# A change to a kernel

A Trainium2 kernel in raw Bass for eight cores. Each change is traced through the code before it is run; then its result is given, and at the end why.

## The inputs

From the reference program:

~~~python
kernel_name = 'mk_decoder_preln_d1_seqx_r8_e34ec3'
~~~

The reference program's inputs, by name, type and shape, before any split over the cores:

~~~text
x: float32 [16, 128, 256]
ctx_512: float32 [16, 128, 64]
L0_attn_W_qkv: float32 [256, 3072]
L0_attn_W_out: float32 [2048, 256]
L0_attn_s: float32 [1, 8, 4]
L0_xattn_Wq: float32 [2048, 256]
L0_xattn_w_kc_q: float32 [16, 128, 192]
L0_xattn_w_kc_kv: float32 [16, 128, 64]
L0_xattn_W_qr: float32 [16, 192, 64]
L0_xattn_W_kr: float32 [16, 64, 64]
L0_xattn_Wo: float32 [256, 2048]
L0_ffn_router_w: float32 [8, 256]
L0_ffn_norm_w: float32 [256]
L0_ffn_gate_w: float32 [8, 256, 128]
L0_ffn_up_w: float32 [8, 256, 128]
L0_ffn_down_w: float32 [8, 128, 256]
~~~

## The kernel

This version passes the check below. Parts that the changes do not touch are left out, as marked.

~~~python
import numpy as np
import concourse.bass as bass
from concourse import mybir
from contextlib import ExitStack
F32 = mybir.dt.float32
F32R = mybir.dt.float32r
I32 = mybir.dt.int32
ALU = mybir.AluOpType
ACT = mybir.ActivationFunctionType
AX = mybir.AxisListType
NCORES = 8
BATCHES = 16
NB = BATCHES // NCORES
P = 128
D = 256
DC = D // P
HD = 64
# ... lines 18 to 20 left out
SU, CU = 4, 2
SELF = NB * SU
UNITS = SELF + NB * CU
NSTAGE = 3
ROOT_MAGIC = 0x5f3759df
ALSO_TIMES = [HD ** -0.5, -1.0, 0.5]
RSTEPS = 8
WARM = (14, 10)
PROJ = ["k", "q0", "q1", "q2", "q3", "v"]
ROPED = ["k", "q0", "q1", "q2", "q3"]
NPROJ, NROPE = len(PROJ), len(ROPED)
# ... lines 32 to 39 stand in the diff
def self_inputs(n):
    b, u = divmod(n, SU)
    own = lambda *what: [(b, w) for w in what]
# ... lines 43 to 57 stand in the diff
    _qk = [(_w, _b) for _b, _w in _turned] + ([("ln", 1)] if _n == 0 else [])
    _weights = [("p0", _n - 2), ("p1", _n - 2)] if _n >= 2 else []
    TURNS += _weights + _qk if _n == 3 else _qk + _weights
    TURNS += {5: [("kv", 0)], 7: [("ln", 2)], 8: [("kv", 1)]}.get(_n, [])
    _banks = [("proj", _b, PROJ.index(_w)) for _b, _w in _made]
    BANKS += _banks[:1] + MID.get(_n, []) + EARLY.get(_n, []) + _banks[1:] + LATE.get(_n, [])
TURNS += [("p0", 8), ("p1", 8), ("ln", 3), ("p0", 9), ("p1", 9), ("p0", 10), ("p1", 10), ("p0", 11), ("p1", 11),
          ("h", 0), ("h", 1), ("h", 2), ("h", 3)]
BANKS += [("n", 3), ("cq", 3), ("gate", 0), ("up", 0), ("gate", 2), ("up", 2)]
def decoder_layer(nc, x, ctx, wqkv, wout, sink, wqr_t, wkr_t, wkcq_t, wq, wkckv, wo_t, router, norm_w,
                  experts, ident, mask, rope, rope_c, tri, out):
    with ExitStack() as stack:
        def sb(name, shape, dt=F32):
            return stack.enter_context(nc.sbuf_tensor(name, shape, dt))
        def sem(name):
            return stack.enter_context(nc.semaphore(name))
# ... lines 74 to 77 left out
        stage = [sb(f"stage{i}", [P, 1024]) for i in range(NSTAGE)]
        big_w = [sb(f"big_w_{x}", [P, 6144], F32R) for x in ("hi", "lo")]
        wqkv_sb = [w[:].rearrange("p (s c n) -> p s c n", s=NPROJ, c=DC) for w in big_w]
# ... lines 81 to 85 left out
        wkr_sb = sb("wkr_sb", [P, 8, 2 * HD])
        wkckv_sb = over("wkckv_sb", [P, 16, HD], F32, "wkr_sb", 0)
        wkcq_sb = sb("wkcq_sb", [96, 2, 16, P])
        wo_sb = over("wo_sb", [P, 16, D], F32, "wkcq_sb", 0)
# ... lines 90 to 99 left out
        rope_c_sb = sb("rope_c_sb", [P, 2, HD])
        router_sb = sb("router_sb", [P, DC, 8])
        norm_sb = sb("norm_sb", [P, DC])
        router_f = sb("router_f", [P, DC, 8])
        router_w = [sb(f"router_w_{x}", [P, DC, 8], F32R) for x in ("hi", "lo")]
        tri_sb = sb("tri_sb", [P, 8, 8])
# ... lines 106 to 109 left out
        xn_whole = sb("xn_whole", [P, DC, P])
        xn_tf = [over(f"xn_tf{i}", [P, DC, P], F32, f"xn_t{i}_hi", 0) for i in range(2)]
# ... lines 112 to 119 left out
        k_t = [sb(f"k_t{i}", [P, SU, P]) for i in range(2)]
        v_n = [sb(f"v_n{i}", [P, 8, HD]) for i in range(2)]
        ctx_sb = sb("ctx_sb", [P, NB, HD])
        ctx_cos = sb("ctx_cos", [P, NB, HD])
        latents = sb("latents", [P, NB, 2, HD])
        roped = [sb(f"roped{i}", [P, 8, 4, 16]) for i in range(3)]
        fold_b = [over("fold_b0", [P, 512], F32, "xn", 0), over("fold_b1", [P, 512], F32, "roped1", 0)]
        rot = [sb(f"rot{i}", [P, 2, 8, 2, 16]) for i in range(2)]
# ... lines 128 to 134 left out
        flat_probs = [r[:].rearrange("p a b -> p (a b)")[:, 0:1024] for r in rows]
        gate_t = [flat_probs[i][:, 0:512] for i in range(2)]
        gate_s = [flat_probs[i][:, 512:1024] for i in range(2)]
        hidden = [flat_probs[2][:, i * 512:(i + 1) * 512] for i in range(2)]
        up_w = [flat_probs[3][:, i * 512:(i + 1) * 512] for i in range(2)]
# ... lines 140 to 150 left out
        ld_x, ld_const, ld_ident, ld_ctx = sem("ld_x"), sem("ld_const"), sem("ld_ident"), sem("ld_ctx")
        ld_rope = sem("ld_rope")
        ld_stage = [sem(f"ld_stage{i}") for i in range(NSTAGE)]
        ld_early = [sem(f"ld_early{i}") for i in range(NPROJ - NSTAGE)]
        ld_wkcq = [sem(f"ld_wkcq{v}") for v in range(2)]
        ld_wq = [sem(f"ld_wq{half}") for half in range(2)]
        ld_wqr, ld_wkr, ld_wo, ld_wkckv = [sem(f"ld_{x}") for x in ("wqr", "wkr", "wo", "wkckv")]
        ld_ffn = sem("ld_ffn")
        stored = sem("stored")
        w_hi, qkv_lo, qkv_lo_pool, wout_lo, expert_lo = [
# ... lines 161 to 167 stand in the diff
        zeroed = sem("zeroed")
        sink_ready = sem("sink_ready")
        scored, peaked, exped = sem("scored"), sem("peaked"), sem("exped")
        inv_ready, normed, last_normed = [sem(x) for x in ("inv_ready", "normed", "last_normed")]
        p_turned, p_t0_ready, p_t1_ready = sem("p_turned"), sem("p_t0_ready"), sem("p_t1_ready")
        pv_done, o_hi, o_ready, o_used = sem("pv_done"), sem("o_hi"), sem("o_ready"), sem("o_used")
        g_done, g_out, b_done, b_out = sem("fold_g_done"), sem("fold_g_out"), sem("fold_b_done"), sem("fold_b_out")
        at_done, at_out = sem("fold_at_done"), sem("fold_at_out")
        a_done, a_out = sem("fold_a_done"), sem("fold_a_out")
        n_done, n_hi, n_out = sem("fold_n_done"), sem("fold_n_hi"), sem("fold_n_out")
        kv_part, kv_copied, kv_turned, kv_ready = [sem(f"kv_{x}") for x in ("part", "copied", "turned", "ready")]
        cq_done, cq_ready = sem("cq_done"), sem("cq_ready")
        rw_ready, logit_done, logit_read = sem("rw_ready"), sem("logit_done"), sem("logit_read")
        r_step, r_arg_ready, r_exped, r_ready = sem("r_step"), sem("r_arg_ready"), sem("r_exped"), sem("r_ready")
        gate_done, up_done, up_read = sem("gate_done"), sem("up_done"), sem("up_read")
        gate_tanh, silu_ready, gates_weighed = sem("gate_tanh"), sem("silu_ready"), sem("gates_weighed")
        hidden_first, hidden_ready = sem("hidden_first"), sem("hidden_ready")
        h_turned, h_t_hi, h_t_ready = sem("h_turned"), sem("h_t_hi"), sem("h_t_ready")
        down_done, y_added = sem("down_done"), sem("y_added")
        def flat(t):
# ... lines 188 to 194 stand in the diff
                return [flat(w)[:, (k - SPLIT_OUT) * 1024:(k - SPLIT_OUT + 1) * 1024] for w in wout_sb]
            k = k if k < SPLIT_OUT else EXPERT_ORDER[k - SPLIT_FFN]
            return [w[:, k * 1024:(k + 1) * 1024] for w in big_w]
        def split_lo(k):
            if k < SPLIT_OUT:
                return (qkv_lo_pool, POOL_SPLITS.index(k) + 1) if k in POOL_SPLITS else \
                    (qkv_lo, VECTOR_SPLITS.index(k) + 1)
            return (wout_lo, k - SPLIT_OUT + 1) if k < SPLIT_FFN else (expert_lo, k - SPLIT_FFN + 1)
        def turn_bank(*item):
            return turn_ps[TURNS.index(item) % 2]
        def proj_bank(*item):
            return proj_ps[BANKS.index(item) % 2]
        def wait_turn_bank(pe, *item):
            i = TURNS.index(item) - 2
# ... lines 209 to 211 left out
            if kind == "ln":
                pe.wait_ge(xn_t_ready, which + 1)
            elif kind == "k":
                pe.wait_ge(k_ready, which + 1)
            elif kind[0] == "q":
                pe.wait_ge(q_ready, SU * which + int(kind[1]) + 1)
# ... lines 218 to 225 left out
        def wait_proj_bank(pe, *item):
            i = BANKS.index(item) - 2
# ... lines 228 to 232 left out
            elif kind == "proj":
                pe.wait_ge(rot_done, NROPE * BANKS[i][1] + which + 1)
            else:
                free = {"g": g_out, "b": b_out, "at": at_out, "a": a_out, "n": n_out, "cq": cq_ready,
# ... lines 237 to 248 left out
        def norm_bank(k):
            return turn_bank("ln", k)[:, 0:D] if k < 2 * NB else y_ps[:, D:2 * D]
        def queries_of(n):
            return q_t[n % 2]
        def last_of_batch(n):
            return n in (SU - 1, SELF - 1, SELF + CU - 1, UNITS - 1)
# ... lines 255 to 261 left out
            return n + 1 if halves_of(n) == 1 else UNITS - CU + 2 * (n - UNITS + CU) + half + 1
        def heads_in(n, half):
            return slice(0, 8) if halves_of(n) == 1 else slice(4 * half, 4 * half + 4)
        def batch_of(n):
            return n // SU if n < SELF else (n - SELF) // CU
        def nothing():
            pass
        block = stack.enter_context(nc.Block())
        @block.sync
        def _(sp):
# ... lines 272 to 278 stand in the diff
            def load_expert(i):
                load_chunk(SPLIT_FFN + i, experts[:, EXPERT_ORDER[i]])
            sp.dma_start(X[:], x.rearrange("b s d -> s b d")).then_inc(ld_x, 16)
            sp.dma_start(ident_sb[:], ident).then_inc(ld_ident, 16)
            load_chunk(0, wqkv[:, 0])
            sp.dma_start(rope_sb[:], rope).then_inc(ld_rope, 16)
            load_chunk(1, wqkv[:, 1])
            sp.dma_start(mask_sb[:], mask).then_inc(ld_const, 16)
            sp.dma_start(sink_sb[:], sink.partition_broadcast(P)).then_inc(ld_const, 16)
            load_chunk(2, wqkv[:, 2])
            for k in range(3, NPROJ):
# ... lines 290 to 303 stand in the diff
            sp.wait_ge(g_done, 2)
            sp.dma_start(wo_sb[:], wo_t).then_inc(ld_wo, 16)
            load_expert(0)
            sp.wait_ge(projected, NPROJ + PROJ.index("q2") + 1)
            sp.dma_start(wq_sb[:, 8:16], wq[:, 8:16]).then_inc(ld_wq[1], 16)
            load_expert(1)
            sp.wait_ge(b_done, 2)
            sp.dma_start(wkckv_sb[:], wkckv).then_inc(ld_wkckv, 16)
            for i in range(2, 6):
                load_expert(i)
            for b in range(NB):
                sp.wait_ge(y_added, b + 1)
                sp.dma_start(out[b], X[:, b, :]).then_inc(stored, 16)
            sp.wait_ge(stored, 16 * NB)
        @block.tensor
        def _(pe):
            def turn(dst, src):
                return nc.tensor.transpose(dst, src, ident_sb[:])
            def accumulate(ps, pairs, start, stop, left_lo, between=nothing, right_lo=None):
                for i, (left, right) in enumerate(pairs):
                    nc.tensor.matmul(ps, left[0], right[0], start=start and i == 0, stop=False)
                    if right_lo is None:
                        nc.tensor.matmul(ps, left[0], right[1], start=False, stop=False)
                if right_lo is not None:
                    pe.wait_ge(*right_lo)
# ... lines 329 to 335 left out
            def turn_norm(k):
                pe.wait_ge(xn_ready, k + 1)
                if k < 2 * NB:
                    wait_turn_bank(pe, "ln", k)
                else:
                    pe.wait_ge(x_added, k - NB + 1)
                ps = norm_bank(k)
                for c in range(DC):
                    last = turn(ps[:, c * P:(c + 1) * P], xn[k % 2][:, c * P:(c + 1) * P])
                last.then_inc(ln_turned, 1)
# ... lines 346 to 353 stand in the diff
                    for c in range(DC):
                        last = nc.tensor.matmul(proj_bank("proj", b, seq)[:], xn_whole[:, c, :], chunk[:, c, :],
# ... lines 356 to 370 stand in the diff
                ps = turn_bank(what, b)
                src = roped[ROPE_BUF[what]][:].rearrange("p a b c -> p (a b c)")
                for m in range(4):
                    last = turn(ps[:, m * P:(m + 1) * P], src[:, m * P:(m + 1) * P])
                last.then_inc(qk_turned, 1)
            def scores(n):
                b, u = batch_of(n), n % SU if n < SELF else 0
                if n < SELF:
                    pe.wait_ge(q_ready, n + 1)
                    if u == 0:
# ... lines 381 to 414 left out
            def weigh_values(n):
# ... lines 416 to 419 left out
                for j in range(2):
                    values = (v_n[n // SU][:, 2 * (n % SU) + j, :] if n < SELF else latents[:, batch_of(n), 0, :])
# ... lines 422 to 424 left out
            def project_out(n):
                w = n % SU if n < SELF else (n - SELF) % CU
                weights = wout_sb if n < SELF else fold_n
                if n < SU:
# ... lines 429 to 432 left out
                if first_of_batch(n) and n:
                    pe.wait_ge(x_added, n // SU if n < SELF else NB + (n - SELF) // CU)
# ... lines 435 to 442 left out
            def fold_queries(v):
                wait_proj_bank(pe, "g", v)
                pe.wait_ge(ld_wqr, 16)
                pe.wait_ge(ld_wkcq[v], 16)
                for m in range(4):
                    for c in range(2):
                        for j in range(2):
                            h = head(4 * v + m, j)
                            last = nc.tensor.matmul(proj_bank("g", v)[j * HD:(j + 1) * HD, m * P:(m + 1) * P],
                                                    wqr_sb[:, c, h, :], wkcq_sb[:, c, h, :],
                                                    start=(c == 0), stop=(c == 1))
                last.then_inc(g_done, 1)
            def fold_keys(v):
                wait_proj_bank(pe, "b", v)
                pe.wait_ge(g_out, v + 1)
                pe.wait_ge(ld_wkr, 16)
                for m in range(4):
                    last = nc.tensor.matmul(proj_bank("b", v)[:, m * P:(m + 1) * P], fold_g[v][:, m * P:(m + 1) * P],
                                            wkr_sb[:, 4 * v + m, :], start=True, stop=True)
                last.then_inc(b_done, 1)
            def fold_inputs(t):
                wait_proj_bank(pe, "at", t)
                pe.wait_ge(b_out, t // 2 + 1)
                pe.wait_ge(ld_wq[t // 2], 16)
                for i in range(2):
                    for j in range(2):
                        cols = slice(((2 * t + i) % 4) * P + j * HD, ((2 * t + i) % 4) * P + (j + 1) * HD)
                        last = nc.tensor.matmul(proj_bank("at", t)[j * HD:(j + 1) * HD, i * D:(i + 1) * D],
# ... lines 471 to 491 left out
            def latent_queries(i):
                b, u = divmod(i, CU)
                if u == 0:
                    pe.wait_ge(xn_t_ready, NB + b + 1)
# ... lines 496 to 500 left out
                for m in range(4):
                    for c in range(DC):
                        last = nc.tensor.matmul(latent_query_bank(i)[:, m * P:(m + 1) * P],
                                                fold_a[:, c, 4 * u + m, :], xn_tf[b][:, c, :],
# ... lines 505 to 510 left out
            fill = {"g": fold_queries, "b": fold_keys, "at": fold_inputs, "a": turn_inputs, "n": fold_outputs,
                    "cq": latent_queries}
            def logits(b):
                pe.wait_ge(xn_t_ready, 2 * NB + b + 1)
                pe.wait_ge(rw_ready, 4)
                accumulate(y_ps[:, 0:8],
                           [([t[:, c, :] for t in xn_t[b]], [w[:, c, :] for w in router_w]) for c in range(DC)],
                           True, True, (xn_t_ready, 2 * NB + b + 1)).then_inc(logit_done, 1)
            def experts_gate(b, half):
                i, cols = 2 * b + half, slice(half * 512, (half + 1) * 512)
# ... lines 521 to 527 stand in the diff
                else:
                    pe.wait_ge(silu_ready, i - 1)
                accumulate(gate_bank(i)[:],
                           [([t[:, c, :] for t in xn_t[b]], [w[:, c, cols] for w in gate_sb]) for c in range(DC)],
                           True, True, (xn_t_ready, 2 * NB + b + 1)).then_inc(gate_done, 1)
            def experts_up(b, half):
                i, cols = 2 * b + half, slice(half * 512, (half + 1) * 512)
                if i == 0:
                    pe.wait_ge(expert_lo, 6)
                if half == 0:
# ... lines 538 to 542 left out
                accumulate(up_bank(i)[:],
                           [([t[:, c, :] for t in xn_t[b]], [w[:, c, cols] for w in up_sb]) for c in range(DC)],
                           True, True, (xn_t_ready, 2 * NB + b + 1)).then_inc(up_done, 1)
# ... lines 546 to 572 left out
            project(0, "q0")
            turn_qk(0, "k")
            project(0, "q1")
            turn_qk(0, "q0")
            for n in range(10):
# ... lines 578 to 589 left out
                if n >= 2:
                    turn_weights(n - 2, MID.get(n, ()) if n < 9 else ())
# ... lines 592 to 609 left out
                for piece, i in LATE.get(n, ()):
# ... lines 611 to 654 left out
        def _(dve):
# ... lines 656 to 662 left out
            def inverse_root(dst, width):
                var, half, guess, fix = [r[:, 0:width] for r in root]
                nc.vector.tensor_scalar(half, var, -0.5, None, ALU.mult)
                yield from then(nc.vector.tensor_scalar(guess.bitcast(I32), var.bitcast(I32), -0.5,
                                                        float(ROOT_MAGIC), ALU.mult, ALU.add))
                for i in range(3):
# ... lines 669 to 673 left out
                    yield from then(nc.vector.scalar_tensor_tensor(
                        out=dst if i == 2 else guess, in0=fix, scalar=1.5, in1=guess, op0=ALU.add, op1=ALU.mult))
            def statistics(k, b):
                nc.vector.bn_stats(ln_st[:, k, :], X[:, b, :]).then_inc(stats, 1)
            def center_tokens(k, b, scale=None):
                if k >= 2:
                    dve.wait_ge(ln_turned, k - 1)
# ... lines 681 to 687 left out
            def first_norms():
# ... lines 689 to 696 left out
                yield from then(nc.vector.tensor_scalar(root[0][:], ln_mv[:, 0:NB, 1], LN_EPS, None, ALU.add))
                yield from inverse_root(ln_rs[0][:, :, 0], NB)
                also(0, slice(0, NB))
            def residual_and_norm(i):
                b, part = i % NB, 1 + i // NB
                k = NB + i
                dve.wait_ge(o_used, (SU * (i + 1)) if i < NB else SELF + CU * (i - NB + 1))
                nc.vector.tensor_tensor(X[:, b, :], y_ps[:, 0:D], X[:, b, :], ALU.add).then_inc(x_added, 1)
# ... lines 705 to 712 left out
                own, rms = root[0][:, 0:1], root[0][:, 1:2]
                yield from then(nc.vector.tensor_scalar(own, ln_mv[:, k, 1:2], LN_EPS, None, ALU.add))
                if part == 2:
                    yield from then(nc.vector.reciprocal(rms, own))
                    nc.vector.tensor_scalar(ln_square[:, b:b + 1], rms, 2.0, None, ALU.mult)
                    yield from then(nc.vector.tensor_scalar(rms, rms, ln_mv[:, k, 1:2], RMS_EPS, ALU.mult, ALU.add))
# ... lines 719 to 730 left out
            def steps_of(chain, count):
                return [lambda: next(chain, None)] * count
            def low_half(dst, whole, hi):
                return nc.vector.tensor_tensor(dst, whole, hi.bitcast(F32), ALU.subtract)
            def split(k):
                dve.wait_ge(w_hi, k + 1)
                hi, lo = split_place(k)
                low_half(lo, landing(k)[0], hi).then_inc(split_lo(k)[0], 1)
            def take_tokens(k, hi_too=False):
                hi, lo = xn_t[k % 2]
# ... lines 741 to 747 stand in the diff
                i = b * NROPE + r
                src = proj_bank("proj", b, seq)[:].rearrange("p (h t a d) -> p h t a d", t=2, a=2, d=16)[:, :, :, 0, :]
                dve.wait_ge(plain_out, i + 1)
                if i >= 2:
                    dve.wait_ge(roped_done, i - 1)
                for x in range(2):
                    last = nc.vector.scalar_tensor_tensor(
# ... lines 755 to 766 stand in the diff
                elif not scaled_here(1, b):
                    dve.wait_ge(scale_ready, b + 2)
                for half in range(2):
                    dve.wait_ge(scored, 2 * n + half + 1)
                    nc.vector.memset(gate_keeper[:, 2 * buf + half:2 * buf + half + 1], 0.0)
                    for i in range(4):
                        h = 4 * half + i
                        last = nc.vector.tensor_tensor_reduce(
                            out=rows[buf][:, h, 1:P + 1], in0=score_ps[half][:, i * P:(i + 1) * P],
                            in1=(mask_sb if masked else no_mask)[:],
                            scale=-1.0 if masked or scaled_here(1, b) else ln_also[1][:, b:b + 1],
                            scalar=rows[buf][:, h, P + 1:P + 2] if masked else -MASKED,
                            op0=ALU.add, op1=ALU.min, accum_out=neg_peak[:, buf, h:h + 1])
# ... lines 780 to 803 left out
            def take_heads(n):
                dve.wait_ge(o_hi, n + 1)
                hi, lo = head_out[n % 2]
                low_half(flat(lo), pv_ps[:], flat(hi)).then_inc(o_ready, 1)
            def fold_b_out(v):
                dve.wait_ge(b_done, v + 1)
                if v == 0:
                    dve.wait_ge(ln_turned, NB)
                else:
                    dve.wait_ge(qk_turned, NROPE + ROPED.index("q0") + 1)
# ... lines 814 to 819 left out
            def fold_n_out(t):
                dve.wait_ge(n_hi, t + 1)
                hi, lo = [flat(w)[:, t * 512:(t + 1) * 512] for w in fold_n]
                low_half(lo, proj_bank("n", t)[:], hi).then_inc(n_out, 1)
            def router_weights():
                dve.wait_ge(ld_ffn, 16 * 3)
                for c in range(DC):
                    nc.vector.tensor_scalar(router_f[:, c, :], router_sb[:, c, :], norm_sb[:, c:c + 1], None,
# ... lines 828 to 832 left out
            def router(b):
# ... lines 834 to 846 left out
                own = r_log[:, :, None].to_broadcast([P, 8, 8])
                nc.vector.tensor_tensor(r_gt[:], other, own, ALU.is_gt)
                yield from step(nc.vector.tensor_tensor(r_eq[:], other, own, ALU.is_equal))
                yield from step(nc.vector.tensor_tensor(r_eq[:], r_eq[:], tri_sb[:], ALU.mult))
                yield from step(nc.vector.tensor_tensor(r_gt[:], r_gt[:], r_eq[:], ALU.add))
# ... lines 852 to 864 left out
            def gate_silu(b, half):
# ... lines 866 to 869 left out
                nc.vector.scalar_tensor_tensor(out=gate_s[half], in0=gate_t[half], scalar=1.0,
                                               in1=gate_bank(i)[:], op0=ALU.add, op1=ALU.mult)\
# ... lines 872 to 886 left out
                nc.vector.tensor_tensor(by_expert, by_expert, r_cw[1][:, 4:8][:, :, None].to_broadcast([P, 4, P]),
                                        ALU.mult).then_inc(gates_weighed, 1)
            def take_hidden(b, half):
                dve.wait_ge(h_t_hi, 2 * b + half + 1)
                hi, lo = hidden_t[half]
                low_half(flat(lo), turn_bank("h", 2 * b + half)[:], flat(hi)).then_inc(h_t_ready, 1)
            def expert_residual(b):
                dve.wait_ge(down_done, 2 * b + 2)
                nc.vector.tensor_tensor(X[:, b, :], (pv_ps, y_ps)[b][:, 0:D], X[:, b, :], ALU.add)\
                    .then_inc(y_added, 1)
# ... lines 897 to 917 stand in the diff
                    inverse_sums(n - 1)
                if n == 3:
                    take_heads(0)
                if n == 0:
                    take_tokens(1)
                if n >= 2 and n not in (3, 7, 9):
                    take_weights(n - 2)
                for b, what in rotated:
                    rotate(b, what)
                if n == 3:
# ... lines 928 to 931 left out
                for piece, i in MID.get(n, []) + EARLY.get(n, []):
                    if piece in fold_out and n not in (7, 9):
                        fold_out[piece](i)
                for piece, i in LATE.get(n, []):
# ... lines 936 to 946 left out
            norm_2, router_0 = residual_and_norm(2), router(0)
            inverse_sums(10)
            peaks(11, [nothing] * 4 + [lambda: inverse_sums(10, 1)] + steps_of(norm_2, 3))
            weave(norm_2, nothing, lambda: inverse_sums(11), lambda: take_weights(10, both=True),
                  lambda: inverse_sums(11, 1), normalise_last, lambda: take_tokens(4, hi_too=True),
# ... lines 952 to 954 left out
            weave(residual_and_norm(3), *[nothing] * 6, lambda: gate_silu(0, 1), nothing, lambda: take_tokens(5))
            take_hidden(0, 0)
            weave(router(1))
# ... lines 958 to 965 left out
            take_hidden(1, 1)
            expert_residual(1)
        @block.scalar
        def _(act):
            def split(k):
                place, loaded = landing(k)
                act.wait_ge(*loaded)
                if k >= SPLIT_FFN:
                    act.wait_ge(projected, NB * NPROJ)
# ... lines 975 to 982 stand in the diff
                        .then_inc(xn_t_hi, 1)
            def take_plain(b, what):
                seq = PROJ.index(what)
                act.wait_ge(projected, b * NPROJ + seq + 1)
                act.wait_ge(scale_ready, 1)
                ps = proj_bank("proj", b, seq)
                scale = proj_scale(b, what)
                if what == "v":
                    nc.scalar.activation(v_n[b][:].rearrange("p a b -> p (a b)"), ps[:], ACT.Copy, scale=scale)\
                        .then_inc(v_out, 1)
                    return
                if b * NROPE + ROPE_BEFORE[what] >= 0:
                    act.wait_ge(qk_turned, b * NROPE + ROPE_BEFORE[what] + 1)
                dst = roped[ROPE_BUF[what]][:].rearrange("p h (t a) d -> p h t a d", a=2)[:, :, :, 1, :]
                src = ps[:].rearrange("p (h t a d) -> p h t a d", t=2, a=2, d=16)[:, :, :, 1, :]
                nc.scalar.activation(dst, src, ACT.Copy, scale=scale).then_inc(plain_out, 1)
            def take_qk(b, what):
                act.wait_ge(qk_turned, b * NROPE + ROPED.index(what) + 1)
                ps = turn_bank(what, b)
                if what == "k":
                    nc.scalar.activation(flat(k_t[b]), ps[:], ACT.Copy).then_inc(k_ready, 1)
                else:
                    n = b * SU + int(what[1])
                    if n >= 2:
                        act.wait_ge(scored, 2 * n - 2)
                    nc.scalar.activation(flat(q_t[n % 2]), ps[:], ACT.Copy).then_inc(q_ready, 1)
            def take_latents(b):
                act.wait_ge(kv_turned, b + 1)
                act.wait_ge(scored, 2 * SU * (b + 1))
                nc.scalar.activation(k_t[b][:, 0, :], turn_bank("kv", b)[:, 0:P], ACT.Copy).then_inc(kv_ready, 1)
            def take_latent_queries(i):
                act.wait_ge(cq_done, i + 1)
                act.wait_ge(scored, 2 * (SELF + i) - 2)
                nc.scalar.activation(flat(queries_of(SELF + i)), latent_query_bank(i)[:], ACT.Copy)\
# ... lines 1017 to 1030 left out
            def take_weights(n, both=False):
                if n:
                    act.wait_ge(pv_done, n)
                if both:
                    act.wait_ge(p_turned, 2 * n + 1)
                    nc.scalar.activation(probs_t[0][:], turn_bank("p0", n)[:], ACT.Copy).then_inc(p_t0_ready, 1)
                act.wait_ge(p_turned, 2 * n + 2)
                nc.scalar.activation(probs_t[1][:], turn_bank("p1", n)[:], ACT.Copy).then_inc(p_t1_ready, 1)
            def take_heads(n):
# ... lines 1040 to 1042 left out
                nc.scalar.activation(flat(head_out[n % 2][0]), pv_ps[:], ACT.Copy).then_inc(o_hi, 1)
            def fold_g_out(v):
                act.wait_ge(g_done, v + 1)
                nc.scalar.activation(fold_g[v][:], proj_bank("g", v)[:], ACT.Copy).then_inc(g_out, 1)
            def fold_at_out(t):
# ... lines 1048 to 1052 left out
                nc.scalar.activation(fold_at[t % 2][:], proj_bank("at", t)[:], ACT.Copy).then_inc(at_out, 1)
            def fold_a_out(t):
                act.wait_ge(a_done, t + 1)
                nc.scalar.activation(fold_a[:, :, 2 * t:2 * t + 2, :],
                                     proj_bank("a", t)[:].rearrange("p (c i k) -> p c i k", c=DC, i=2), ACT.Copy)\
                    .then_inc(a_out, 1)
            def fold_n_out(t):
                act.wait_ge(n_done, t + 1)
                act.wait_ge(o_used, SU + t // 2 + 1)
                nc.scalar.activation(flat(fold_n[0])[:, t * 512:(t + 1) * 512], proj_bank("n", t)[:], ACT.Copy)\
# ... lines 1063 to 1073 left out
            def scale_up(b, half):
# ... lines 1075 to 1081 left out
                for e in range(4):
                    cols = slice(e * P, (e + 1) * P)
                    last = nc.scalar.activation(up_w[half][:, cols], up_bank(i)[:, cols], ACT.Copy,
                                                scale=r_cw[b][:, 4 * half + e:4 * half + e + 1])
                last.then_inc(up_read, 1)
            def take_hidden(b, half):
                i = 2 * b + half
                act.wait_ge(h_turned, i + 1)
                if b:
                    act.wait_ge(down_done, i - 1)
# ... lines 1092 to 1099 stand in the diff
            split(1)
            take_plain(0, "q0")
            take_qk(0, "k")
            split(2)
# ... lines 1104 to 1116 stand in the diff
                        take_plain(b, what)
                    for piece, i in MID.get(n, ()):
                        if piece == "at":
                            fold_at_out(i)
                    if n >= 2 and n not in (3, 7, 9):
                        take_weights(n - 2)
                    if n == 9:
                        take_heads(7)
                        fold_n_out(2)
                    if n == 7:
                        take_latent_queries(1)
                    for piece, i in EARLY.get(n, ()):
                        if piece == "at":
# ... lines 1130 to 1132 left out
                if n == 0:
                    take_tokens(1)
# ... lines 1135 to 1138 left out
                if n == 7:
                    take_tokens(2)
# ... lines 1141 to 1148 left out
                for piece, i in (MID.get(n, []) if n == SELF else []) + LATE.get(n, []):
                    if piece in fold_out:
                        fold_out[piece](i)
                if n in OUT_STEP:
                    split(SPLIT_OUT + OUT_STEP[n])
                for i in EXPERT_STEP.get(n, ()):
                    split(SPLIT_FFN + i)
            take_weights(8, both=True)
            take_tokens(3)
# ... lines 1158 to 1160 left out
            split(SPLIT_FFN + 4)
            take_latent_queries(2)
            split(SPLIT_FFN + 5)
# ... lines 1164 to 1173 left out
            take_tokens(5)
# ... lines 1175 to 1184 left out
        def _(pool):
# ... lines 1186 to 1195 left out
            def add_rotated(b, what):
                i = b * NROPE + ROPED.index(what)
                pool.wait_ge(rot_done, i + 1)
                dst = roped[ROPE_BUF[what]][:].rearrange("p h (t a) d -> p h t a d", a=2)[:, :, :, 0, :]
                for t in range(2):
                    last = nc.gpsimd.tensor_tensor(dst[:, :, t, :], rot[i % 2][:, 0, :, t, :],
                                                   rot[i % 2][:, 1, :, 1 - t, :], ALU.add)
                last.then_inc(roped_done, 1)
            def split(k):
                pool.wait_ge(w_hi, k + 1)
                if k >= SPLIT_FFN and EXPERT_ORDER[k - SPLIT_FFN] < 4:
                    pool.wait_ge(at_done, 4)
                hi, lo = split_place(k)
                nc.gpsimd.tensor_tensor(lo, landing(k)[0], hi.bitcast(F32), ALU.subtract)\
                    .then_inc(split_lo(k)[0], 1)
            def place_sinks(u):
# ... lines 1212 to 1218 stand in the diff
            def gate_times_up(half):
                pool.wait_ge(silu_ready, half + 1)
                pool.wait_ge(up_read, half + 1)
                nc.gpsimd.tensor_tensor(hidden[half], gate_s[half], up_w[half], ALU.mult).then_inc(hidden_first, 1)
            def rotate_latents():
                pool.wait_ge(ld_ctx, 16 * 2)
                half = HD // 2
                nc.gpsimd.tensor_tensor(ctx_cos[:], ctx_sb[:], rope_c_sb[:, 0][:, None].to_broadcast([P, NB, HD]),
                                        ALU.mult).then_inc(kv_part, 1)
                pool.wait_ge(kv_part, 1)
                nc.gpsimd.tensor_tensor(ctx_sb[:], ctx_sb[:], rope_c_sb[:, 1][:, None].to_broadcast([P, NB, HD]),
                                        ALU.mult).then_inc(kv_part, 1)
                pool.wait_ge(kv_part, 2)
                for side in range(2):
                    nc.gpsimd.tensor_tensor(latents[:, :, side, 0:half], ctx_cos[:, :, 0:half], ctx_sb[:, :, half:HD],
                                            ALU.add)
                    last = nc.gpsimd.tensor_tensor(latents[:, :, side, half:HD], ctx_cos[:, :, half:HD],
# ... lines 1236 to 1252 stand in the diff
                    split(SPLIT_OUT + OUT_STEP[n])
                if n == 4:
                    rotate_latents()
                for i in EXPERT_STEP.get(n, ()):
                    split(SPLIT_FFN + i)
            normalise(11)
            for half in range(2):
                gate_times_up(half)
def _rope_tables():
    inv = np.power(np.float32(1.0 / 1024.0), np.linspace(0.0, 1.0, 16, dtype=np.float32)).astype(np.float32)
# ... lines 1263 to 1271 left out
def _layouts(x, ctx_512, L0_attn_W_qkv, L0_attn_W_out, L0_attn_s, L0_xattn_Wq, L0_xattn_w_kc_q,
# ... lines 1273 to 1279 left out
    wqkv = banks.reshape(DC, P, NPROJ, 512).transpose(1, 2, 0, 3).reshape(P, NPROJ, 1024)
    wout = L0_attn_W_out.reshape(4, 2, 4, HD, D).transpose(0, 2, 1, 3, 4).reshape(2048, D)
    sink = L0_attn_s.reshape(4, 2, 4).transpose(0, 2, 1).reshape(32)
    rope, rope_c = _rope_tables()
# ... lines 1284 to 1296 left out
    tri = np.broadcast_to((pos[None, :8] < pos[:8, None]).astype(np.float32), (P, 8, 8))
    return dict(
        x=x, ctx=ctx_512, wqkv=wqkv, wout=rows(wout).reshape(P, 4, 1024), sink=sink, wqr_t=wqr,
        wkr_t=wkr, wkcq_t=wkcq, wq=rows(L0_xattn_Wq),
        wkckv=L0_xattn_w_kc_kv.transpose(1, 0, 2), wo_t=rows(L0_xattn_Wo.T),
        router=rows(L0_ffn_router_w.T), norm_w=rows(L0_ffn_norm_w), experts=experts,
        ident=np.eye(P, dtype=np.float32), mask=mask, rope=rope, rope_c=rope_c, tri=tri)
def kernel(**inputs):
# ... lines 1305 to 1309 left out
    split = {"x", "ctx"}
    arrays, args = [{} for _ in range(NCORES)], {}
    for name, a in laid_out.items():
        shares = a.reshape(NCORES, NB, *a.shape[1:]) if name in split else [a] * NCORES
# ... lines 1314 to 1321 left out
~~~

## The check

Each version is built for the chip and then run in the instruction-level simulator with its race detector on. The run must end, and the outputs must be finite and agree with the reference within bounds. A version can fail by a data race, a semaphore race, a deadlock, NaN or inf, wrong values, a read of memory that it has not written, or a refusal by the build. The simulator fills memory that was never written with NaN and refuses most reads of bytes that still belong to an earlier tile. The race detector takes semaphore waits and drains, with what follows from them, as order. Queue order serves between TensorE's matmuls and transposes, except in the row-tile case below; on another engine it does not order a compute instruction's write after an earlier compute instruction's read, whatever the distance. It also counts as data races, when nothing orders them, two engines on one PSUM bank and 32-partition quadrant, reads included; two matmuls from different row tiles of one tiling mode into one bank and quadrant; and two Pool instructions in which different Q7 cores both read or both write the same 16 partitions, the cores being counted from each operand's start partition. A wait on an engine's compute instruction covers its earlier compute instructions. Most reads of SBUF or PSUM bytes last written under another tensor's name are refused, padding included.

## Change 1, to the kernel above

~~~diff
--- before.py
+++ after.py
@@ -32,8 +32,7 @@
 ROPE_BUF = {"k": 0, "q0": 1, "q1": 2, "q2": 0, "q3": 2}
 ROPE_BEFORE = {"k": 3 - NROPE, "q0": 1 - NROPE, "q1": 4 - NROPE, "q2": 0, "q3": 2}
 SPLIT_OUT, SPLIT_FFN, NSPLIT = 6, 10, 16
-POOL_SPLITS, VECTOR_SPLITS = [1, 5], [0, 2, 3, 4]
-WHOLE = 3
+POOL_SPLITS, VECTOR_SPLITS = [0, 1, 2], [3, 4, 5]
 EXPERT_ORDER = [4, 5, 0, 1, 2, 3]
 OUT_STEP = {0: 0, 1: 1, 3: 2, 4: 3}
 EXPERT_STEP = {5: [0], 6: [1], 7: [2], 8: [3], 10: [4, 5]}
@@ -43,15 +42,15 @@
     next_ = lambda *what: [(b + 1, w) for w in what if b + 1 < NB]
     if n >= SELF:
         return [], [], []
-    return [(own("q2"), own("q2"), own("q1")),
-            (own("q3", "v"), own("q3"), own("q2")),
+    return [(own("q2", "q3") if b == 0 else own("q2"), own("q2"), own("q1")),
+            (own("v") if b == 0 else own("q3", "v"), own("q3"), own("q2")),
             (next_("k", "q0"), next_("k", "q0"), own("q3")),
             (next_("q1"), next_("q1"), next_("k", "q0"))][u]
 TURNS = [("ln", 0), ("k", 0), ("q0", 0)]
 BANKS = [("proj", 0, s) for s in range(3)]
-MID = {2: [("b", 0)], 5: [("at", 1)], 6: [("a", 1)], 7: [("a", 3)], 8: [("n", 0)], 9: [("n", 2)]}
+MID = {3: [("b", 0)], 5: [("at", 1)], 6: [("a", 1)], 7: [("a", 3)], 8: [("n", 0)], 9: [("n", 2)]}
 EARLY = {5: [("a", 0)], 6: [("at", 3)]}
-LATE = {0: [("g", 0)], 1: [("g", 1)], 3: [("b", 1)], 4: [("at", 0)], 5: [("at", 2)], 6: [("a", 2)],
+LATE = {1: [("g", 0)], 2: [("g", 1)], 3: [("b", 1)], 4: [("at", 0)], 5: [("at", 2)], 6: [("a", 2)],
         7: [("cq", 0), ("cq", 1)], 8: [("n", 1)]}
 for _n in range(10):
     _made, _, _turned = self_inputs(_n)
@@ -161,7 +160,6 @@
             sem(f"w_{x}") for x in ("hi", "qkv_lo", "qkv_lo_pool", "wout_lo", "expert_lo")]
         x_added, stats, norm_step, scale_ready = [sem(x) for x in ("x_added", "stats", "norm_step", "scale_ready")]
         xn_ready, ln_turned, xn_t_hi, xn_t_ready = sem("xn_ready"), sem("ln_turned"), sem("xn_t_hi"), sem("xn_t_ready")
-        xn_whole_ready = sem("xn_whole_ready")
         projected, v_out = sem("projected"), sem("v_out")
         plain_out, rot_done, roped_done, qk_turned = sem("plain_out"), sem("rot_done"), sem("roped_done"), sem("qk_turned")
         k_ready, q_ready = sem("k_ready"), sem("q_ready")
@@ -188,7 +186,7 @@
             return t[:].rearrange("p a b -> p (a b)")
         def landing(k):
             if NSTAGE <= k < NPROJ:
-                return flat_probs[NPROJ - k], (ld_early[k - NSTAGE], 16)
+                return flat_probs[k - NSTAGE + 1], (ld_early[k - NSTAGE], 16)
             return stage[k % NSTAGE][:], (ld_stage[k % NSTAGE], 16 * (1 if k < NSTAGE else k // NSTAGE))
         def split_place(k):
             if SPLIT_OUT <= k < SPLIT_FFN:
@@ -272,7 +270,7 @@
             def load_chunk(k, src):
                 if k >= NPROJ:
                     sp.wait_ge(*split_lo(k - NSTAGE if k >= NPROJ + NSTAGE else k - NPROJ))
-                    if k - NPROJ < WHOLE:
+                    if k - NPROJ < NSTAGE:
                         sp.wait_ge(projected, k - NPROJ + 1)
                 place, (loaded, _) = landing(k)
                 sp.dma_start(place, src).then_inc(loaded, 16)
@@ -290,14 +288,14 @@
                 load_chunk(k, wqkv[:, k])
             sp.dma_start(wqr_sb[:], wqr_t).then_inc(ld_wqr, 16)
             sp.dma_start(wkcq_sb[:, :, 0:8], wkcq_t[:, :, 0:8]).then_inc(ld_wkcq[0], 16)
+            sp.dma_start(wkcq_sb[:, :, 8:16], wkcq_t[:, :, 8:16]).then_inc(ld_wkcq[1], 16)
+            sp.dma_start(wkr_sb[:], wkr_t).then_inc(ld_wkr, 16)
+            sp.dma_start(ctx_sb[:], ctx.rearrange("b l d -> l b d")).then_inc(ld_ctx, 16)
+            sp.dma_start(rope_c_sb[:], rope_c).then_inc(ld_ctx, 16)
+            for dst, src in ((router_sb, router), (norm_sb, norm_w), (tri_sb, tri)):
+                sp.dma_start(dst[:], src).then_inc(ld_ffn, 16)
             for k in range(3):
                 load_chunk(SPLIT_OUT + k, wout[:, k])
-            sp.dma_start(wkcq_sb[:, :, 8:16], wkcq_t[:, :, 8:16]).then_inc(ld_wkcq[1], 16)
-            sp.dma_start(ctx_sb[:], ctx.rearrange("b l d -> l b d")).then_inc(ld_ctx, 16)
-            sp.dma_start(rope_c_sb[:], rope_c).then_inc(ld_ctx, 16)
-            sp.dma_start(wkr_sb[:], wkr_t).then_inc(ld_wkr, 16)
-            for dst, src in ((router_sb, router), (norm_sb, norm_w), (tri_sb, tri)):
-                sp.dma_start(dst[:], src).then_inc(ld_ffn, 16)
             sp.wait_ge(projected, NPROJ + PROJ.index("q0") + 1)
             sp.dma_start(wq_sb[:, 0:8], wq[:, 0:8]).then_inc(ld_wq[0], 16)
             load_chunk(SPLIT_OUT + 3, wout[:, 3])
@@ -346,8 +344,8 @@
             def project(b, what):
                 seq = PROJ.index(what)
                 wait_proj_bank(pe, "proj", b, seq)
-                if b == 0 and seq < WHOLE:
-                    pe.wait_ge(xn_whole_ready, 1)
+                if b == 0:
+                    pe.wait_ge(xn_t_ready, 1)
                     place, loaded = landing(seq)
                     pe.wait_ge(*loaded)
                     chunk = place.rearrange("p (c n) -> p c n", c=DC)
@@ -356,15 +354,12 @@
                                                 start=c == 0, stop=c == DC - 1)
                     last.then_inc(projected, 1)
                     return
-                if seq in (0, WHOLE):
-                    pe.wait_ge(xn_t_hi, b + 1)
-                first_use = (b == 0) == (seq >= WHOLE)
-                if first_use:
-                    pe.wait_ge(w_hi, seq + 1)
+                if seq == 0:
+                    pe.wait_ge(xn_t_hi, b)
+                pe.wait_ge(w_hi, seq + 1)
                 accumulate(proj_bank("proj", b, seq)[:],
                            [([t[:, c, :] for t in xn_t[b]], [w[:, seq, c, :] for w in wqkv_sb]) for c in range(DC)],
-                           True, True, (xn_t_ready, b + 1),
-                           right_lo=split_lo(seq) if first_use else None).then_inc(projected, 1)
+                           True, True, (xn_t_ready, b + 1), right_lo=split_lo(seq)).then_inc(projected, 1)
             def turn_qk(b, what):
                 pe.wait_ge(roped_done, b * NROPE + ROPED.index(what) + 1)
                 wait_turn_bank(pe, what, b)
@@ -521,7 +516,7 @@
                 if i == 0:
                     pe.wait_ge(expert_lo, 4)
                 if half == 0:
-                    pe.wait_ge(xn_t_hi, NB + b + 1)
+                    pe.wait_ge(xn_t_hi, NB + b)
                     wait_proj_bank(pe, "gate", i)
                 elif b == 0:
                     pe.wait_ge(peaked, 2 * UNITS)
@@ -741,7 +736,7 @@
                 if hi_too:
                     dve.wait_ge(ln_turned, k + 1)
                     nc.vector.tensor_copy(flat(hi), norm_bank(k)).then_inc(xn_t_hi, 1)
-                dve.wait_ge(xn_t_hi, k + 1 if k < NB else k + 1 - NB)
+                dve.wait_ge(xn_t_hi, k if k < NB else k - NB)
                 low_half(flat(lo), norm_bank(k), flat(hi)).then_inc(xn_t_ready, 1)
             def rotate(b, what):
                 r, seq = ROPED.index(what), PROJ.index(what)
@@ -755,12 +750,21 @@
                         out=rot[i % 2][:, x], in0=src, scalar=proj_scale(b, what),
                         in1=rope_sb[:, x][:, None].to_broadcast([P, 8, 2, 16]), op0=ALU.mult, op1=ALU.mult)
                 last.then_inc(rot_done, 1)
+            def add_rotated(b, what):
+                i = b * NROPE + ROPED.index(what)
+                dve.wait_ge(rot_done, i + 1)
+                dst = roped[ROPE_BUF[what]][:].rearrange("p h (t a) d -> p h t a d", a=2)[:, :, :, 0, :]
+                for t in range(2):
+                    last = nc.vector.tensor_tensor(dst[:, :, t, :], rot[i % 2][:, 0, :, t, :],
+                                                   rot[i % 2][:, 1, :, 1 - t, :], ALU.add)
+                last.then_inc(roped_done, 1)
             def peaks(n, others=(), middle=()):
                 buf, u, masked = n % 4, n % SU, n < SELF
                 if n >= 4:
                     dve.wait_ge(p_turned, 2 * (n - 3))
                 elif n:
-                    dve.wait_ge(*split_lo(NPROJ - n))
+                    dve.wait_ge(*split_lo(NSTAGE + n - 1))
+                    dve.wait_ge(projected, NSTAGE + n)
                 b = batch_of(n)
                 if masked:
                     dve.wait_ge(sink_ready, buf + 1)
@@ -897,21 +901,17 @@
             dve.wait_ge(zeroed, 1)
             dve.wait_ge(ld_x, 16)
             weave(first_norms())
-            take_tokens(0)
-            split(0)
             dve.wait_ge(ld_rope, 16)
-            rotate(0, "k")
-            rotate(0, "q0")
-            split(2)
-            rotate(0, "q1")
+            for what in ("k", "q0", "q1"):
+                rotate(0, what)
+                add_rotated(0, what)
             dve.wait_ge(ld_const, 16 * 2)
             fold_out = {"b": fold_b_out, "a": fold_a_out, "n": fold_n_out}
             for n in range(10):
                 _, rotated, _ = self_inputs(n)
                 peaks(n, middle=[lambda: take_heads(6)] if n == 9 else ())
-                if n == 0:
-                    split(3)
-                    split(4)
+                if n < 3:
+                    split(3 + n)
                 if n >= 4 and n not in (7, 9):
                     take_heads(n - 3)
                 if n and n != 7:
@@ -975,8 +975,8 @@
                 nc.scalar.activation(split_place(k)[0], place, ACT.Copy).then_inc(w_hi, 1)
             def take_tokens(k):
                 act.wait_ge(ln_turned, k + 1)
-                if NB <= k < 2 * NB:
-                    nc.scalar.activation(flat(xn_tf[k % 2]), norm_bank(k), ACT.Copy)\
+                if k == 0 or NB <= k < 2 * NB:
+                    nc.scalar.activation(flat(xn_tf[k % 2] if k else xn_whole), norm_bank(k), ACT.Copy)\
                         .then_inc(xn_t_ready, 1)
                 else:
                     nc.scalar.activation(flat(xn_t[k % 2][0]), norm_bank(k), ACT.Copy)\
@@ -1092,8 +1092,6 @@
                 nc.scalar.activation(flat(hidden_t[half][0]), turn_bank("h", i)[:], ACT.Copy).then_inc(h_t_hi, 1)
             act.wait_ge(zeroed, 1)
             nc.scalar.activation(table_keeper[:], no_mask[:, 0:1], ACT.Exp)
-            act.wait_ge(ln_turned, 1)
-            nc.scalar.activation(flat(xn_whole), norm_bank(0), ACT.Copy).then_inc(xn_whole_ready, 1)
             take_tokens(0)
             split(0)
             take_plain(0, "k")
@@ -1104,13 +1102,12 @@
             take_plain(0, "q1")
             take_qk(0, "q0")
             split(3)
-            split(4)
             fold_out = {"g": fold_g_out, "at": fold_at_out, "n": fold_n_out}
             for n in range(10):
                 made, _, turned = self_inputs(n)
                 def between():
-                    if n == 0:
-                        split(5)
+                    if n in (0, 1):
+                        split(4 + n)
                     for b, what in turned if n == 3 else ():
                         take_qk(b, what)
                     for b, what in made[:1]:
@@ -1212,7 +1209,8 @@
                 if u == 0:
                     pool.wait_ge(ld_const, 16 * 2)
                 else:
-                    pool.wait_ge(*split_lo(NPROJ - u))
+                    pool.wait_ge(*split_lo(NSTAGE + u - 1))
+                    pool.wait_ge(projected, NSTAGE + u)
                 nc.gpsimd.tensor_scalar(rows[u][:, :, P + 1].rearrange("p (j m) -> p m j", j=2),
                                         sink_sb[:, 8 * u:8 * u + 8].rearrange("p (m j) -> p m j", j=2), -1.0, None,
                                         ALU.mult).then_inc(sink_ready, 1)
@@ -1236,17 +1234,17 @@
                                                    ctx_sb[:, :, 0:half], ALU.add)
                 last.then_inc(kv_copied, 1)
             nc.gpsimd.memset(no_mask[:], 0.0).then_inc(zeroed, 1)
-            add_rotated(0, "k")
-            add_rotated(0, "q0")
-            split(1)
-            add_rotated(0, "q1")
             place_sinks(0)
-            split(5)
-            for u in range(1, SU):
-                place_sinks(u)
+            pool.wait_ge(roped_done, 3)
+            for k in POOL_SPLITS[:2]:
+                split(k)
             for n in range(12):
                 if n:
                     normalise(n - 1)
+                if n < 3:
+                    place_sinks(n + 1)
+                if n == 1:
+                    split(POOL_SPLITS[2])
                 for b, what in self_inputs(n)[1]:
                     add_rotated(b, what)
                 if n in OUT_STEP:
~~~

### Trace

1. Hunks in order.
- Constants: `POOL_SPLITS` becomes [0,1,2], `VECTOR_SPLITS` [3,4,5]; `WHOLE` goes.
- `self_inputs`: for b=0, q3 is made at n=0 and only v at n=1. b0 moves from n=2 to n=3, g0 and g1 to the ends of n=1 and n=2.
- `xn_whole_ready` goes; early chunks 3, 4, 5 land in `flat_probs` 1, 2, 3.
- SP: constants load before the wout chunks.
- PE: all batch-0 projections read `xn_whole` and raw chunks; `xn_t_hi` counts drop by one.
- DVE: gains `add_rotated`, new waits in `peaks`, and splits 3, 4, 5 at n=0, 1, 2.
- ACT: `take_tokens(0)` writes `xn_whole`; split 4 runs at n=0 and split 5 at n=1.
- Pool: splits 0, 1 before the loop, 2 at n=1; sinks 1 to 3 at n=0 to 2; rotation adds from q2 on.

2. Token counts. `xn_t_ready`: k=0 gives 1 (ACT), k=1 gives 2 (DVE), k=2 and 3 give 3 and 4 (ACT). `xn_t_hi`: k=1 gives 1, k=4 gives 2, k=5 gives 3. DVE waits `k if k < NB else k - NB`: 1, 2, 3. PE waits b=1 for batch 1 and `NB + b` = 2, 3 for the gates. All match. Could ACT's and DVE's increments of `xn_t_ready` race? DVE's k=1 follows its wait on `xn_t_hi` 1, and ACT issues that after `take_tokens(0)`; a wait covers earlier ACT work. `xn_t[0]` is first needed at k=4, when both halves are written under their own names.

3. Projection banks. The new list begins k, q0, q1, q2, q3, v, g0, k', q0', g1, q1', b0, b1, q2', at0 (primes are batch 1). The old list also had at0 at index 14, so later parity is unchanged. Predecessors two back:
- q3 waits q1's `rot_done` 3; v waits q2's 4, met by DVE at n=0.
- g0 waits q3's 5, met at n=1; k' waits `v_out`; q0' waits `g_out` 1, from ACT's late list at n=1.
- g1 waits k' rotated, met at n=2; q1' waits q0' rotated; b0 waits `g_out` 2, from ACT at n=2.
- b1 waits q1' rotated, and q2' waits `b_out` 1, both from DVE at n=3.

No consumer needs a later producer here.

4. Rope buffers. q3 uses `roped[2]`, and `take_plain` waits `qk_turned` 2+1=3, q1's turn. That turn needs `roped_done` 3, now from DVE before its loop, and `k_ready` 1 for its bank, so q3 at n=0 is not circular. Does DVE's own reuse of `rot` race? `rotate` for i=2 waits `roped_done` 1, and `add_rotated` waits `rot_done`, so both same-engine hazards carry semaphore waits. Pool does `pool.wait_ge(roped_done, 3)` before its first increment of that semaphore, which closes the two-engine question. The scale read by the first rotate follows `plain_out` 1, and ACT had waited `scale_ready`.

5. Raw chunks in the probability rows. Chunk 3 lies in `flat_probs[1]`. Its readers are ACT split 3, DVE split 3 and PE's fourth projection. `place_sinks(1)` waits `split_lo(3)` = (`qkv_lo`, 1) and `projected` 4. For u=2: `qkv_lo` 2 and `projected` 5; for u=3: 3 and 6. `peaks(1..3)` use the same pairs. ACT's read is covered because DVE's split waits on `w_hi`. PE waits `ld_early` itself through `landing`. All readers are covered.

6. Stage reuse. SP loads chunks 6, 7, 8 after `qkv_lo_pool` 1, 2, 3 and `projected` 1, 2, 3. `k - NPROJ < NSTAGE` keeps the old range, as `WHOLE` was 3. Chunk 8 waits for Pool's n=1; ACT first needs it at n=3. The hoisted constants have no waits, so wkcq and wkr are not behind this stall.

7. Order of `w_hi`. ACT does splits 0 to 3 before the loop and 4 at n=0. Then `if n in OUT_STEP` runs split 6 at the end of n=0, and split 5 comes at n=1. Increment 6 is therefore chunk 6 and increment 7 is chunk 5. DVE's `split(5)` waits only `w_hi` 6, which does not cover the chunk-5 write. Can it read `big_w` hi chunk 5 too early?

8. `split(5)` on DVE stands after `peaks(2)`. A cover through `q_ready` 3 is doubtful: p1 at n=2 reuses q3's turn bank, and `take_weights(0)` waits for p1, so outside n=3 `take_qk` has to stand ahead of that part of `between`. ACT's `take_qk(0, "q2")` then need not follow split 5.

9. Another path: `peaks(2)` waits `sink_ready` 3, from Pool's `place_sinks(2)` at n=1. Earlier on Pool, at n=0, `split(SPLIT_OUT + OUT_STEP[n])` is split 6, waiting `w_hi` 7. The seventh increment is ACT's split 5. So ACT split 5 → Pool wait → `sink_ready` 3 → `peaks(2)` → DVE split 5. The hi write and the `ld_early[2]` arrival are ordered by accident. The Pool split of chunk 6 is covered too, as increment 6 is earlier on ACT. PE reads hi chunk 5 only for batch 1 at n=5; its `peaks`/score chain is past this point.

10. Does Pool waiting for 7 at n=0 deadlock? ACT must reach split 5 in n=1. It needs q2 turned (`roped_done` 4; Pool adds q2 before that split) and `peaks(1)` (`sink_ready` 2; `place_sinks(1)` comes earlier in n=0). DVE reaches `peaks(1)` after split 3, `take_tokens(1)` and rotate q2, none of which needs a later Pool action. ACT's split 6 needs chunk 6, hence Pool split 0, already done. Normalising unit 0 is first needed by the weight turns at n=2. No cycle shows.

11. Pool at n=1: `normalise(0)` needs DVE's `inverse_sums(0)` at n=1; `place_sinks(2)` needs DVE split 4 (`w_hi` 5, ACT at n=0) and q3 projected. Then `split(2)`. Pool at n=2: `place_sinks(3)` needs DVE split 5 and v projected; `peaks(3)` comes later. No circle.

12. Batch-1 projections each wait `w_hi` seq+1 and `split_lo(seq)` in the middle: Pool counts 1, 2, 3, then DVE counts 1, 2, 3. Chunk 2's low half is made at Pool n=1, and q1' is used at n=3. `fold_b_out(0)` at n=3 still waits `ln_turned` 2 before overwriting `xn`, and at0 uses it at n=4. Whether anything hidden overlays `xn_whole` is in lines left out.

13. The new operands are the fp32 kinds already used for k, q0 and q1, and DVE's added sums read SBUF on equal partitions. The riskiest access is DVE's chunk-5 split under the misordered `w_hi` count; Pool's wait for 7 ahead of `sink_ready` 3 closes it. No failure remains in the printed lines, so the forecast is a pass, with some doubt for unseen placements.

Verdict before the run: it passes the check (chance of passing: 77 in 100).

### Result

The version passed the check.

## Why change 1 passed

A near version deadlocked:

~~~text
DeadlockException: Deadlock detected!
simulate(): machine quiescent with 12 timeline(s) still parked — deadlock:
  Core 0: PE waits for DVE, DVE waits for PE.
  Core 0: PE is stuck at I-489 (EventSemaphore, just before kernel.py:322): rot_done (Sem137) is 9 and must be >= 10. DVE I-1382 (TensorScalarPtr, kernel.py:749) would add 1, but comes 3 instructions after I-1378, where DVE is stuck.
  Core 0: DVE is stuck at I-1378 (TensorCopy, kernel.py:806): p_turned (Sem150) is 6 and must be >= 7. PE I-503 (Matmult, kernel.py:319) would add 1, but comes 11 instructions after I-489, where PE is stuck; 17 more instructions would add to it.
[cut]
~~~

From that version to this one (the hunks that bear on the fault; one other is left out):

~~~diff
--- before.py
+++ after.py
@@ -43,13 +43,13 @@
     if n >= SELF:
         return [], [], []
-    return [(own("q2", "q3"), own("q2"), own("q1")),
-            (own("v"), own("q3"), own("q2")),
+    return [(own("q2", "q3") if b == 0 else own("q2"), own("q2"), own("q1")),
+            (own("v") if b == 0 else own("q3", "v"), own("q3"), own("q2")),
             (next_("k", "q0"), next_("k", "q0"), own("q3")),
             (next_("q1"), next_("q1"), next_("k", "q0"))][u]
 TURNS = [("ln", 0), ("k", 0), ("q0", 0)]
 BANKS = [("proj", 0, s) for s in range(3)]
-MID = {2: [("b", 0)], 5: [("at", 1)], 6: [("a", 1)], 7: [("a", 3)], 8: [("n", 0)], 9: [("n", 2)]}
+MID = {3: [("b", 0)], 5: [("at", 1)], 6: [("a", 1)], 7: [("a", 3)], 8: [("n", 0)], 9: [("n", 2)]}
 EARLY = {5: [("a", 0)], 6: [("at", 3)]}
-LATE = {0: [("g", 0)], 1: [("g", 1)], 3: [("b", 1)], 4: [("at", 0)], 5: [("at", 2)], 6: [("a", 2)],
+LATE = {1: [("g", 0)], 2: [("g", 1)], 3: [("b", 1)], 4: [("at", 0)], 5: [("at", 2)], 6: [("a", 2)],
         7: [("cq", 0), ("cq", 1)], 8: [("n", 1)]}
 for _n in range(10):
~~~

The delicate place is the batch-1 projections around unit 5. `BANKS` alternates two PSUM banks, so each fill waits for the item two back to be emptied. For a "proj" item other than v, that wait is `pe.wait_ge(rot_done, NROPE * BANKS[i][1] + which + 1)`.

In the near version, `own("q2", "q3")` and `own("v")` also held for batch 1. The order was q2', q3', at0, then v' opening n=5. v' therefore waited for q3', that is `rot_done` 5+4+1 = 10. DVE rotates q3' only at n=5, after `take_weights(3)`, which likely is the stuck TensorCopy waiting for `p_turned` 7. PE would give that 7 with unit 3's weight turn, 11 instructions past its own wait. The message shows both sides: `rot_done` is 9 and `p_turned` is 6.

The `if b == 0 else own("q3", "v")` arm prevents it. Batch 1 now runs q2', at0, q3', at1, a0, v'. q3' waits for q2' (`rot_done` 9, rotated at n=4), and v' waits for at1, which ACT empties.

Batch 0 may keep the early q3, because v waits for q2 (`rot_done` 4), and no weights are turned before n=2. The deciding rule comes from the code, and the message confirms the cycle.

On a chip. No chip run of this version is shown, and a pass in the simulator leaves that open.

The trace in hindsight. The forecast was right. Step 3 decided the bank order. Its list recounts correctly: at0 is at index 14 before and after, and every predecessor named is right. It stopped at at0, though, and relied on unchanged parity, so the v' wait at n=5, where the near version hung, was never traced. Step 13 named the chunk-5 split as the riskiest access instead. That ordering also holds: `w_hi` reaches 7 with chunk 5, and Pool's chunk-6 split waits for 7 before `sink_ready` 3.

One reason in step 5 does not hold for chunk 5: DVE's `split(5)` waits for `w_hi` 6, which is chunk 6, so that wait does not cover ACT's read of `flat_probs[3]`. Steps 7 and 9 supply the order that does, through Pool's wait for 7 and `sink_ready` 3. Step 8, the `between` placement, and step 9's claim about PE's score chain rested on left-out lines. The pass settles step 12's doubt about an overlay on `xn_whole` and step 13's about unseen placements, in the simulator only.

To carry over. When projections move between steps in a two-bank rotation, recompute the item two back for every batch, and check that the engine emptying it does not first wait for work queued behind the blocked fill.
